# A change to a kernel

A Trainium2 kernel in raw Bass. Each change is traced through the code before it is run; then its result is given, and at the end why.

## The inputs

The reference program's inputs, by name, type and shape:

~~~text
L0_attn_x: float32 [2, 512, 512]
L0_attn_Wq: float32 [512, 512]
L0_attn_Wk: float32 [512, 128]
L0_attn_Wv: float32 [512, 128]
L0_attn_Wo: float32 [512, 512]
L0_ffn_w1q: float32 [1376, 128]
L0_ffn_a1: float32 [2, 512]
L0_ffn_b1: float32 [1376, 2]
L0_ffn_w3q: float32 [1376, 128]
L0_ffn_a3: float32 [2, 512]
L0_ffn_b3: float32 [1376, 2]
L0_ffn_w2q: float32 [512, 344]
L0_ffn_a2: float32 [2, 1376]
L0_ffn_b2: float32 [512, 2]
L1_attn_wq: float32 [512, 4096]
L1_attn_wk: float32 [512, 1024]
L1_attn_wv: float32 [512, 1024]
L1_attn_wo: float32 [4096, 512]
L1_ffn_w_gate_up: float32 [2752, 512]
L1_ffn_w_down: float32 [512, 1376]
~~~

## The kernel

This version passes the check below. Parts that the changes do not touch are left out, as marked.

~~~python
from contextlib import ExitStack
import concourse.bass as bass
from concourse import mybir
F32 = mybir.dt.float32
F32R = mybir.dt.float32r
BF16 = mybir.dt.bfloat16
ALU = mybir.AluOpType
ACT = mybir.ActivationFunctionType
AX_X = mybir.AxisListType.X
P = 128
B, T, D = 2, 512, 512
KT = D // P
NT = B * T // P
QT = T // P
# ... lines 15 to 23 stand in the diff
    RING = 3
    def __init__(self, nc, m, ctx, name, banks, folded=False, fresh=False, stats=False, first=0, count=NT, ring=RING,
                 row=None):
        sb = lambda n, shape: ctx.enter_context(nc.sbuf_tensor(f"{name}_{n}", shape, F32))
        sem = lambda n: ctx.enter_context(nc.semaphore(f"{name}_{n}"))
        self.nc, self.m, self.folded, self.fresh = nc, m, folded, fresh
        self.first, self.count, self.ring = first, count, ring
# ... lines 31 to 33 left out
        self.row = row or sb("row", [P, ring, D])
        self.bank = banks[0:ring]
# ... lines 36 to 44 left out
    def link(self, dve, ins):
        self.steps += 1
        ins.then_inc(self.chain, 1)
        dve.wait_ge(self.chain, self.steps)
# ... lines 49 to 53 left out
    def variances(self, dve):
        nc, m = self.nc, self.m
        if self.stats:
            for t in self.all_tiles():
                if self.fresh:
                    dve.wait_ge(m.x_loaded[t // 2], 16)
                last = nc.vector.bn_stats(m.stats[:, t, :], m.x[:, t, :])
            self.link(dve, last)
        for t in self.all_tiles():
            last = nc.vector.bn_aggr(self.mv[:, t, :], m.stats[:, t, :])
# ... lines 64 to 79 left out
    def parts(self, dve):
# ... lines 81 to 87 left out
    def rows(self, dve, t):
# ... lines 89 to 101 left out
    def low(self, dve, t):
        nc, m = self.nc, self.m
        dve.wait_ge(self.hi_done, t + 1)
        nc.vector.tensor_tensor(m.h_lo[:, :, self.tokens(t)],
                                self.bank[t % self.ring][:, :].rearrange("p (k n) -> p k n", k=KT),
                                m.h_hi[:, :, self.tokens(t)].bitcast(F32), ALU.subtract).then_inc(self.lo_done, 1)
        if self.folded:
            dve.wait_ge(self.f_hi_done, t + 1)
            nc.vector.tensor_tensor(m.f_lo[:, self.tokens(t)], self.fbank[t % self.ring][:, 0:P],
                                    m.f_hi[:, self.tokens(t)].bitcast(F32), ALU.subtract).then_inc(self.lo_done, 1)
# ... lines 112 to 114 left out
    def high(self, act, t):
        nc, m = self.nc, self.m
        act.wait_ge(self.turned, t + 1)
        nc.scalar.activation(m.h_hi[:, :, self.tokens(t)],
                             self.bank[t % self.ring][:, :].rearrange("p (k n) -> p k n", k=KT), ACT.Copy).then_inc(self.hi_done, 1)
        if self.folded:
            nc.scalar.activation(m.f_hi[:, self.tokens(t)], self.fbank[t % self.ring][:, 0:P],
                                 ACT.Copy).then_inc(self.f_hi_done, 1)
    def turn(self, pe, t):
# ... lines 124 to 130 left out
        for k in range(KT):
            last = nc.tensor.transpose(self.bank[t % self.ring][:, k * P:(k + 1) * P],
                                       self.row[:, t % self.ring, k * P:(k + 1) * P], m.ident[:, :])
        if self.folded:
            last = nc.tensor.transpose(self.fbank[t % self.ring][:, 0:P], self.quarter[:, t % self.ring, :], m.ident[:, :])
        last.then_inc(self.turned, 1)
    def wait(self, pe, tiles):
        pe.wait_ge(self.lo_done, self.per_tile * tiles)
NRAW = 6
NRAW_A = 5
def load_attention_piece(sp, m, inp, g, k):
    slot = k % NRAW_A
    if k > HPG + 1:
        h = HPG * g + k - HPG - 2
        sp.dma_start(m.raw[:, slot, :], inp["L1_attn_wo"][h * P:(h + 1) * P, :]).then_inc(m.loaded[slot], 16)
        return
    name, col = ("L1_attn_wk", g) if k == 0 else ("L1_attn_wv", g) if k > HPG else ("L1_attn_wq", HPG * g + k - 1)
    src = inp[name].rearrange("(k p) n -> p k n", p=P)[:, :, col * P:(col + 1) * P]
    sp.dma_start(m.raw[:, slot, :].rearrange("p (k n) -> p k n", k=KT), src).then_inc(m.loaded[slot], 16)
def feed_forward_piece(x, s, p):
    w = FF_TILES[s % len(FF_TILES)][1]
    slot = (3 * s + p) % NRAW
    if p == 2:
        return x[0:w, slot, :]
    return x[:, slot, 0:KT * w].rearrange("p (k n) -> p k n", k=KT)
def load_feed_forward_piece(sp, m, inp, s, p):
    at, w = FF_TILES[s % len(FF_TILES)]
# ... lines 158 to 164 stand in the diff
    RING = [J_CUM[i] + i for i in range(QT)]
    RING_ALL = J_ALL + QT
    S_BANK0 = [0, 1, 0, 0]
    S_BANKS = [1, 2, 4, 4]
    S_CUM = [0, 1, 3, 7]
    S_ALL = 11
    NC = 6
    V = NC - 1
    NX = NC + 1
    with ExitStack() as ctx:
        sb = lambda n, shape, dt=F32: ctx.enter_context(nc.sbuf_tensor(f"a1_{n}", shape, dt))
        ps = lambda n: ctx.enter_context(nc.psum_tensor(f"a1_{n}", [P, 512], F32))
        sem = lambda n: ctx.enter_context(nc.semaphore(f"a1_{n}"))
        w_hi, w_lo = sb("w_hi", [P, NC, KT, P], F32R), sb("w_lo", [P, NC, KT, P], F32R)
        wo_hi, wo_lo = sb("wo_hi", [P, HPG, D], F32R), sb("wo_lo", [P, HPG, D], F32R)
        p_hi, p_lo = sb("p_hi", [P, B, NC, T], F32R), sb("p_lo", [P, B, NC, T], F32R)
        raw_p = sb("raw_p", [P, 2, T])
        rot_a, rot_b = sb("rot_a", [P, 2, T]), sb("rot_b", [P, 2, T])
        prob = [sb("prob0", [P, HPG, 3 * P]), sb("prob1", [P, HPG, 4 * P])]
        pt_hi, pt_lo = sb("pt_hi", [P, 2, 512], F32R), sb("pt_lo", [P, 2, 512], F32R)
        c_hi, c_lo = sb("c_hi", [P, 2, 512], F32R), sb("c_lo", [P, 2, 512], F32R)
# ... lines 186 to 205 left out
        def _(sp):
            def load(g, k):
                n = 10 * g + k - NRAW_A
                if n >= 0:
                    if n % 10 < NC:
                        sp.wait_ge(w_ready, NC * (n // 10) + n % 10 + 1)
                    else:
                        sp.wait_ge(wo_ready, HPG * (n // 10) + n % 10 - NC + 1)
# ... lines 214 to 228 left out
        def _(pe):
# ... lines 230 to 233 left out
            def project(u, c, parts=range(KT)):
                g, b = u // 2, u % 2
                bank = projected(u, c)
# ... lines 237 to 245 left out
                for k in parts:
                    last = three(bank[:, :], w_hi[:, c, k, :], w_lo[:, c, k, :], m.h_hi[:, k, tok], m.h_lo[:, k, tok],
# ... lines 248 to 250 left out
            def turn_v(u):
                pe.wait_ge(x_read, NC * (u + 1))
                for t in range(QT):
                    last = nc.tensor.transpose(xbank[:, t * P:(t + 1) * P], raw_p[:, V % 2, t * P:(t + 1) * P],
                                               m.ident[:, :])
                last.then_inc(x_made, 1)
            def scores(u, i, bank):
                b, n, per = u % 2, (i + 1) * P, HPG // S_BANKS[i]
# ... lines 259 to 271 left out
            def turn(u, i, j):
# ... lines 273 to 277 left out
                for h in range(HPG):
                    last = nc.tensor.transpose(ring[n % 2][:, h * P:(h + 1) * P],
                                               prob[i % 2][:, h, j * P:(j + 1) * P], m.ident[:, :])
                last.then_inc(ringed, 1)
            def weigh(u, i, j):
# ... lines 283 to 290 left out
                last = three(cbank[:, :], p_hi[:, b, V, v], p_lo[:, b, V, v], pt_hi[:, n % 2, :], pt_lo[:, n % 2, :],
                             j == 0, j == i)
                last.then_inc(pt_used, 1)
            def out_project(u, i):
# ... lines 295 to 297 left out
                for h in range(HPG):
                    if u % 2 == 0 and i == 0:
                        pe.wait_ge(wo_ready, HPG * g + h + 1)
                    last = three(ring[n % 2][:, :], c_hi[:, i % 2, h * P:(h + 1) * P], c_lo[:, i % 2, h * P:(h + 1) * P],
# ... lines 302 to 382 left out
        def _(dve):
            def maxima(u, i, banks):
                per, n = HPG // S_BANKS[i], (i + 1) * P
# ... lines 386 to 392 left out
            def normalise(u, i):
                for pair in range(2):
# ... lines 395 to 398 left out
                    for h in (2 * pair, 2 * pair + 1):
                        pr = prob[i % 2][:, h, 0:(i + 1) * P]
                        last = nc.vector.tensor_scalar(pr, pr, rinv[:, i % 2, h:h + 1], None, ALU.mult)
# ... lines 402 to 505 left out
        def _(act):
            def exponentials(u, i, heads):
                per = HPG // S_BANKS[i]
# ... lines 509 to 686 left out
def project0(nc, m, wqkv, fresh):
    NQ, NKV = NG * HPG, NG
    QW, KW = NQ * HD0, NKV * HD0
    W = QW + 2 * KW
# ... lines 691 to 695 left out
    with ExitStack() as ctx:
        sb = lambda n, shape, dt=F32: ctx.enter_context(nc.sbuf_tensor(f"p0_{n}", shape, dt))
        ps = lambda n: ctx.enter_context(nc.psum_tensor(f"p0_{n}", [P, 512], F32))
        sem = lambda n: ctx.enter_context(nc.semaphore(f"p0_{n}"))
        raw_w = sb("raw_w", [P, KT, W])
        w_hi, w_lo = sb("w_hi", [P, KT, W], F32R), sb("w_lo", [P, KT, W], F32R)
# ... lines 702 to 715 left out
        def _(pe):
            ln.turn(pe, 0)
            ln.turn(pe, 1)
            for t in range(NT):
# ... lines 720 to 725 left out
                for bank, cols in ((qbank, slice(0, QW)), (kvbank, slice(QW, W))):
                    n = cols.stop - cols.start
                    for k in range(KT):
# ... lines 729 to 734 left out
                        last = nc.tensor.matmul(out, m.h_lo[:, k, h], w_hi[:, k, cols], start=False, stop=(k == KT - 1))
# ... lines 736 to 764 left out
        def _(dve):
# ... lines 766 to 777 left out
            for t in range(NT):
# ... lines 779 to 794 left out
                src = row[:, t % 2, :].rearrange("p (h s n) -> p h s n", s=2, n=half)
                dst = rot_b[:, t % 2, :].rearrange("p (h s n) -> p h s n", s=2, n=half)
                nc.vector.tensor_tensor(dst[:, :, 0, :], src[:, :, 1, :], table(m.nsin0, heads), ALU.mult)
                nc.vector.tensor_tensor(dst[:, :, 1, :], src[:, :, 0, :], table(m.sin0, heads),
                                        ALU.mult).then_inc(rotated, 1)
# ... lines 800 to 803 left out
        def _(pool):
            for k in range(KT):
                pool.wait_ge(w_hi_done, k + 1)
                nc.gpsimd.tensor_tensor(w_lo[:, k, :], raw_w[:, k, :], w_hi[:, k, :].bitcast(F32),
                                        ALU.subtract).then_inc(w_ready, 1)
            for t in range(NT):
                pool.wait_ge(rotated, t + 1)
                nc.gpsimd.tensor_tensor(rot_a[:, t % 2, :], rot_a[:, t % 2, :], rot_b[:, t % 2, :],
                                        ALU.add).then_inc(summed, 1)
                pool.wait_ge(hi_done, 2 * t + 2)
                nc.gpsimd.tensor_tensor(m.k2[:, t, :, 2:4, :], twice(rot_a[:, t % 2, QW:QW + KW]),
                                        m.k2[:, t, :, 0:2, :].bitcast(F32), ALU.subtract).then_inc(k_ready, 1)
def attend0(nc, m, wo):
    wo_v = wo.rearrange("(k p) n -> p k n", p=P)
    TICKS = J_ALL
    S_BANKS = [1, 2, 4, 4]
    S_CUM = [0, 1, 3, 7]
    S_ALL = 11
# ... lines 822 to 834 left out
    VW = HD0 + V1
    S64 = slice(64, 64 + 2 * HPG)
# ... lines 837 to 846 left out
    DRAIN = ticks.index((2 * NG, BEHIND))
    with ExitStack() as ctx:
        sb = lambda n, shape, dt=F32: ctx.enter_context(nc.sbuf_tensor(f"a0_{n}", shape, dt))
        ps = lambda n: ctx.enter_context(nc.psum_tensor(f"a0_{n}", [P, 512], F32))
# ... lines 851 to 857 stand in the diff
        prob = sb("prob", [P, NE, 512])
        p_hi, p_lo = sb("p_hi", [P, NP, 512], F32R), sb("p_lo", [P, NP, 512], F32R)
# ... lines 860 to 866 stand in the diff
        loaded, ones_set, split_set = sem("loaded"), sem("ones_set"), sem("split_set")
        qk_turned, scored, t_scored, weighed, shifted, backed = (sem(n) for n in (
            "qk_turned", "scored", "t_scored", "weighed", "shifted", "backed"))
        maxed, parted, max_rows, c_read, divided, head_ready = (sem(n) for n in (
# ... lines 871 to 876 left out
        def _(sp):
            sp.dma_start(raw_wo[:, :, :], wo_v).then_inc(loaded, 16)
        @block.tensor
        def _(pe):
# ... lines 881 to 886 left out
            def turn_qk(u, s):
                wait_qkbank()
                for r in range(QT):
# ... lines 890 to 894 left out
                    last = nc.tensor.transpose(qkbank[0:64, r * P:(r + 1) * P],
                                               x.bitcast(F32).rearrange("p s n -> p (s n)"), m.ident[:, :])
                last.then_inc(qk_turned, 1)
                count["turned"] += 1
# ... lines 899 to 910 stand in the diff
            def turned_scores(mm):
# ... lines 912 to 923 stand in the diff
                                            start=False, stop=True)
                last.then_inc(t_scored, 1)
            def weigh(mm):
# ... lines 927 to 939 left out
            def turn_back(u, i):
# ... lines 941 to 944 left out
                for h in range(HPG):
                    last = nc.tensor.transpose(hbank[:, h * VW:(h + 1) * VW], head_t[0:VW, n % 2, h * P:(h + 1) * P],
                                               m.ident[0:VW, 0:VW])
                last.then_inc(backed, 1)
# ... lines 949 to 962 left out
            def turn_tile(t):
# ... lines 964 to 968 left out
                for k in range(KT):
                    heads = slice(k * P // HD0, (k + 1) * P // HD0)
                    last = nc.tensor.transpose(turned[t % 2][:, k * P:(k + 1) * P],
                                               head[:, t, heads, :].rearrange("p h n -> p (h n)"), m.ident[:, :])
                last.then_inc(c_turned, 1)
            def project_tile(t):
# ... lines 975 to 980 left out
                for k in range(KT):
# ... lines 982 to 984 left out
                    last = nc.tensor.matmul(out, c_lo[:, t % 2, k, :], wo_hi[:, k, :], start=False, stop=(k == KT - 1))
# ... lines 986 to 998 left out
        def _(dve):
            def maxima(u, i, bank):
                per, n, e = HPG // S_BANKS[i], (i + 1) * P, S_ALL * u + S_CUM[i] + bank
# ... lines 1002 to 1005 left out
            def part_maxima(u, i):
                n = QT * u + i
                hi, lo = slice(64, 64 + HPG), slice(64 + HPG, 64 + 2 * HPG)
# ... lines 1009 to 1038 left out
            def add_parts(u, i):
                n = QT * u + i
                dve.wait_ge(divided, 3 * n + 2)
                nc.vector.tensor_tensor(head_sum[:, n % 2, :, :], head_view()[:, :, 0:HD0], head_sum[:, n % 2, :, :],
                                        ALU.add).then_inc(divided, 1)
            def divide(u, i):
                g, t, n = u // 2, (u % 2) * QT + i, QT * u + i
                dve.wait_ge(divided, 3 * n + 3)
                nc.vector.tensor_tensor(head[:, t, HPG * g:HPG * (g + 1), :], head_sum[:, n % 2, :, :],
                                        rsum[:, n % 2, :].unsqueeze(2).to_broadcast([P, HPG, HD0]),
                                        ALU.mult).then_inc(head_ready, 1)
# ... lines 1050 to 1064 left out
            def low(t):
                dve.wait_ge(c_hi_done, t + 1)
                nc.vector.tensor_tensor(c_lo[:, t % 2, :, :], turned[t % 2][:, :].rearrange("p (k n) -> p k n", k=KT),
                                        c_hi[:, t % 2, :, :].bitcast(F32), ALU.subtract).then_inc(c_ready, 1)
            nc.vector.memset(split[:, :], 0.0).then_inc(split_set, 1)
            for at in ticks[:DRAIN]:
                tick(*at)
            low(0)
            low(1)
            for at in ticks[DRAIN:]:
                tick(*at)
            for t in range(NT):
# ... lines 1077 to 1079 left out
                nc.vector.tensor_tensor(m.x[:, t, :], score[t % NS][:, :], m.x[:, t, :], ALU.add).then_inc(added, 1)
# ... lines 1081 to 1083 left out
        def _(act):
            def read_qk(u, s):
                act.wait_ge(qk_turned, TU * u + s + 1)
                if s == 0:
                    if u >= 2:
# ... lines 1089 to 1094 stand in the diff
                    to = q_rows[0:64, s - 1, :, :]
                    src = qkbank[0:64, :].rearrange("p (h n) -> p h n", h=HPG)
                nc.scalar.activation(to, src, ACT.Copy).then_inc(qk_read, 1)
            def exponentials(mm):
# ... lines 1099 to 1102 left out
            def high(mm):
# ... lines 1104 to 1106 left out
                nc.scalar.activation(p_hi[:, mm % NP, :], prob[:, mm % NE, :], ACT.Copy).then_inc(p_hi_done, 1)
            for u, k in ticks:
# ... lines 1109 to 1115 left out
                if u == 0 and k < KT:
                    act.wait_ge(loaded, 16)
                    nc.scalar.activation(wo_hi[:, k, :], raw_wo[:, k, :], ACT.Copy).then_inc(wo_hi_done, 1)
            for t in range(NT):
                act.wait_ge(c_turned, t + 1)
                if t >= 2:
                    act.wait_ge(projected, t - 1)
                nc.scalar.activation(c_hi[:, t % 2, :, :], turned[t % 2][:, :].rearrange("p (k n) -> p k n", k=KT),
# ... lines 1124 to 1130 stand in the diff
                    pool.wait_ge(weighed, mm - NP + 1)
                nc.gpsimd.tensor_tensor(p_lo[:, mm % NP, :], prob[:, mm % NE, :], p_hi[:, mm % NP, :].bitcast(F32),
                                        ALU.subtract).then_inc(p_ready, 1)
                if 2 <= mm < 2 + KT:
                    k = mm - 2
                    pool.wait_ge(wo_hi_done, k + 1)
# ... lines 1137 to 1165 stand in the diff
        out = [ps(f"out{k}") for k in range(QT)]
        gbank, ubank, tbank = [ps("gbank0"), ps("gbank1")], ps("ubank"), ps("tbank")
        ln = LayerNorm(nc, m, ctx, "n1", out, folded=True, fresh=fresh, ring=2)
        next_ln = LayerNorm(nc, m, ctx, "n2a", [gbank[1]], count=QT, ring=1, row=ln.row)
# ... lines 1170 to 1172 left out
        loaded_a, loaded_b, loaded_w, loaded_d = (sem(n) for n in ("loaded_a", "loaded_b", "loaded_w", "loaded_d"))
        s_hi_done, s_lo_done, stacked, chain = (sem(n) for n in ("split_hi", "split_lo", "stacked", "chain"))
        t_made, t_read, gated, upped, silued, prodded, summed, z_hi_done, z_ready = (sem(n) for n in (
            "t_made", "t_read", "gated", "upped", "silued", "prodded", "summed", "z_hi_done", "z_ready"))
# ... lines 1177 to 1185 stand in the diff
        wl = ROW[2][1]
        splits.append((d_raw[0:wl, 2, :], d_hi[0:wl, 2, :], d_lo[0:wl, 2, :]))
        ALL = len(splits)
# ... lines 1189 to 1196 stand in the diff
                sp.dma_start(d_raw[0:w, r, :], inp["L0_w2_t"][at:at + w, :]).then_inc(loaded_d, 16)
            for n, (at, w) in enumerate(tiles):
                sp.dma_start(a2[0:w, n, :], inp["L0_a2"][at:at + w, :]).then_inc(loaded_d, 16)
            if ahead:
                for k in range(NRAW_A):
                    load_attention_piece(sp, m, inp, 0, k)
        @block.scalar
        def _(act):
            ln.roots(act)
            for n, (raw, hi, _) in enumerate(splits):
# ... lines 1207 to 1210 left out
                if n == 1:
                    act.wait_ge(loaded_b, 48)
                if n == 3:
                    act.wait_ge(loaded_w, 16)
                if n == ALL - 2:
                    act.wait_ge(loaded_d, 16 * (NR + NM))
                nc.scalar.activation(hi, raw, ACT.Copy).then_inc(s_hi_done, 1)
# ... lines 1218 to 1224 left out
            def z_high(b, r):
                w = ROW[r][1]
                act.wait_ge(summed, 3 * (NR * b + r) + 3)
                if b:
                    act.wait_ge(downed, 1)
                nc.scalar.activation(z_hi[0:w, r, :], quarters[0:w, (NR * b + r) % 2, :], ACT.Copy).then_inc(z_hi_done, 1)
            for b in range(B):
                for n in range(NM):
# ... lines 1233 to 1235 left out
                    if b and n == 1:
                        z_high(0, NR - 1)
# ... lines 1238 to 1241 left out
                    if n % 4 == 1 and n >= 4:
                        z_high(b, n // 4 - 1)
            z_high(B - 1, NR - 1)
        @block.gpsimd
# ... lines 1246 to 1251 stand in the diff
                z = NR * b + r
                pool.wait_ge(prodded, k + 1)
                q = quarters[0:w, (NR * b + r) % 2, :]
                if c == 1:
                    if z >= 2:
                        pool.wait_ge(z_ready, z - 1)
                    nc.gpsimd.tensor_tensor(q, prod[0:w, (k - 1) % 3, :], prod[0:w, k % 3, :], ALU.add).then_inc(summed, 1)
                elif c:
                    pool.wait_ge(summed, 3 * z + c - 1)
                    nc.gpsimd.tensor_tensor(q, q, prod[0:w, k % 3, :], ALU.add).then_inc(summed, 1)
            def z_low(b, r):
                z, w = NR * b + r, ROW[r][1]
                pool.wait_ge(z_hi_done, z + 1)
                nc.gpsimd.tensor_tensor(z_lo[0:w, r, :], quarters[0:w, (NR * b + r) % 2, :], z_hi[0:w, r, :].bitcast(F32),
                                        ALU.subtract).then_inc(z_ready, 1)
            for b in range(B):
# ... lines 1268 to 1271 left out
        @block.vector
        def _(dve):
            steps = [0]
            def link(ins):
# ... lines 1276 to 1285 stand in the diff
                if t + 1 < QT:
                    ln.rows(dve, t + 1)
                ln.low(dve, t)
            def t_stack(b):
                dve.wait_ge(t_made, b + 1)
# ... lines 1291 to 1303 stand in the diff
                dve.wait_ge(upped, k + 1)
                if k >= 3:
                    dve.wait_ge(t2_made, k - 2)
                    j = k - 3
                    done = 3 * (j // 4) + max(j % 4, 1)
                    dve.wait_ge(summed, done)
                nc.vector.tensor_tensor(prod[0:w, k % 3, :], act_g[0:w, k % 2, :], ubank[0:w, :],
                                        ALU.mult).then_inc(prodded, 1)
            def add_out(b, t):
                xt = m.x[:, QT * b + t, :]
                dve.wait_ge(downed, QT * b + t + 1)
                nc.vector.tensor_tensor(xt, out[t][:, :], xt, ALU.add).then_inc(added, 1)
                if b == 0:
# ... lines 1317 to 1323 stand in the diff
                    multiply(b, n)
                    if b == 0 and 1 <= n <= QT:
                        ln.low(dve, QT - 1 + n)
                    if b == 0 and n < QT:
                        ln.rows(dve, QT + n)
# ... lines 1329 to 1335 stand in the diff
                        add_out(0, 2 * (n - 3))
                        add_out(0, 2 * (n - 3) + 1)
                    if ahead and b and n == FIRST - 2:
                        dve.wait_ge(stats_made, QT)
# ... lines 1340 to 1344 left out
                    if ahead and b and 0 <= n + 1 - FIRST < QT:
                        next_ln.rows(dve, n + 1 - FIRST)
            t2_stack(B - 1)
# ... lines 1348 to 1350 left out
        def _(pe):
            def three(to, l_hi, l_lo, r_hi, r_lo, start, stop):
# ... lines 1353 to 1355 left out
            def down_rank(b):
                tok = slice(b * T, (b + 1) * T)
                for k in range(KT):
                    last = three((tbank, out[QT - 1])[b][0:64, :], a_hi[:, k, :], a_lo[:, k, :], m.h_hi[:, k, tok],
                                 m.h_lo[:, k, tok], k == 0, k == KT - 1)
                last.then_inc(t_made, 1)
# ... lines 1362 to 1364 left out
            pe.wait_ge(s_lo_done, 1)
            down_rank(0)
            def up_base(b, n, second):
                at, w = tiles[n]
                k = NM * b + n
                bank = ubank if second else gate(b, k)
                tok = slice(b * T, (b + 1) * T)
                if second and k >= 1:
# ... lines 1373 to 1379 stand in the diff
                k = NM * b + n
                bank = ubank if second else gate(b, k)
# ... lines 1382 to 1389 stand in the diff
                pe.wait_ge(prodded, k + 1)
                if n == 0:
                    pe.wait_ge(t2_read if b else t_read, 1)
                nc.tensor.matmul(tbank[0:S3, :], a2[0:w, n, :], prod[0:w, k % 3, :], start=(n == 0),
                                 stop=(n == NM - 1)).then_inc(t2_made, 1)
            def down(b, r):
                w = ROW[r][1]
                pe.wait_ge(z_ready, NR * b + r + 1)
                for t in range(QT):
                    if b and r == 0:
                        pe.wait_ge(added, t + 1)
                    if not b and r == 0 and t == QT - 1:
                        pe.wait_ge(t_read, 2)
                    tok = slice(t * P, (t + 1) * P)
                    three(out[t][:, :], z_hi[0:w, r, tok], z_lo[0:w, r, tok], d_hi[0:w, r, :], d_lo[0:w, r, :],
                          r == 0, False)
            def finish(b):
                pe.wait_ge(t2_read, b + 1)
                pe.wait_ge(stacked, 2)
# ... lines 1409 to 1411 left out
            pe.wait_ge(s_lo_done, 3 + NWS)
            for b in range(B):
                for n in range(NM):
# ... lines 1415 to 1428 left out
                    if n == 0 and b == 0:
                        pe.wait_ge(s_lo_done, ALL)
# ... lines 1431 to 1444 left out
def feed_forward1(nc, m, inp, fresh, x_out):
    tiles = FF_TILES
    NM = len(tiles)
    piece = feed_forward_piece
    with ExitStack() as ctx:
        sb = lambda n, shape, dt=F32: ctx.enter_context(nc.sbuf_tensor(f"f1_{n}", shape, dt))
        ps = lambda n: ctx.enter_context(nc.psum_tensor(f"f1_{n}", [P, 512], F32))
        sem = lambda n: ctx.enter_context(nc.semaphore(f"f1_{n}"))
        raw = m.raw
        w_hi, w_lo = sb("w_hi", [P, NRAW, 512], F32R), sb("w_lo", [P, NRAW, 512], F32R)
# ... lines 1455 to 1485 left out
        def _(pe):
# ... lines 1487 to 1490 left out
            def up(s, p):
                b, w = s // NM, tiles[s % NM][1]
                bank = (gbank, ubank)[p][s % 2]
# ... lines 1494 to 1496 left out
                hi, lo = piece(w_hi, s, p), piece(w_lo, s, p)
                for k in range(KT):
                    tok = slice(b * T, (b + 1) * T)
                    last = three(bank[0:w, :], hi[:, k, :], lo[:, k, :], m.h_hi[:, k, tok], m.h_lo[:, k, tok],
                                 k == 0, k == KT - 1)
                last.then_inc((gated, upped)[p], 1)
            def down(s):
# ... lines 1504 to 1506 left out
                hi, lo = piece(w_hi, s, 2), piece(w_lo, s, 2)
                for t in range(QT):
# ... lines 1509 to 1511 left out
                    last = three(out[t][:, :], z_hi[0:w, s % 2, tok], z_lo[0:w, s % 2, tok], hi, lo, n == 0, n == NM - 1)
# ... lines 1513 to 1597 left out
def program(nc, inp, out, phases=("attn0", "ffn0", "attn1", "ffn1")):
    with ExitStack() as ctx:
        sb = lambda n, shape, dt=F32: ctx.enter_context(nc.sbuf_tensor(n, shape, dt))
        sem = lambda n: ctx.enter_context(nc.semaphore(n))
# ... lines 1602 to 1612 left out
        with nc.Block() as block:
            @block.sync
            def _(sp):
                for to, of in ((m.ident, "c_ident"), (m.mask, "c_mask"), (m.mask_t, "c_mask_t"), (m.own, "c_own")):
                    sp.dma_start(to[:, :], inp[of]).then_inc(m.fetched, 16)
                for k in range(NT // 2):
                    sp.dma_start(m.x[:, 2 * k:2 * k + 2, :], x_in[:, 2 * k:2 * k + 2, :]).then_inc(m.x_loaded[k], 16)
            @block.vector
            def _(dve):
                dve.wait_ge(m.fetched, m.fetched_all)
                for to, of in ((m.ident_b, m.ident), (m.mask_b, m.mask), (m.mask_t_b, m.mask_t)):
                    nc.vector.tensor_copy(to[:, :], of[:, :]).then_inc(cast, 1)
        def stage(name):
            scope = ExitStack()
            return scope, lambda n, shape, dt=F32: scope.enter_context(nc.sbuf_tensor(n, shape, dt)), name == phases[0]
# ... lines 1628 to 1648 left out
        if "attn1" in phases:
            scope, ssb, fresh = stage("attn1")
            with scope:
                m.cos1, m.sin1 = ssb("cos1", [P, T]), ssb("sin1", [P, T])
                m.cos1_in, m.sin1_in = inp["c_cos1"], inp["c_sin1"]
                attention1(nc, m, inp, fresh, "ffn1" in phases)
        if "ffn1" in phases:
            scope, ssb, fresh = stage("ffn1")
            with scope:
                feed_forward1(nc, m, inp, fresh, x_out)
            return
        stored = sem("stored")
        with nc.Block() as block:
            @block.sync
            def _(sp):
                sp.dma_start(x_out, m.x[:, :, :]).then_inc(stored, 16)
                sp.wait_ge(stored, 16)
class Memory:
    pass
def laid_out(inputs):
    import numpy as np
    a = {n: np.asarray(v) for n, v in inputs.items()}
# ... lines 1671 to 1688 stand in the diff
def constants():
    import numpy as np
    ident = np.eye(P, dtype=np.float32)
    key, query = np.arange(P)[None, :], np.arange(P)[:, None]
    mask = np.where(key > query, np.float32(-1e30), np.float32(0))
    row, h = np.arange(P)[:, None], np.arange(HPG)[None, :]
# ... lines 1695 to 1701 stand in the diff
    inv = 1.0 / 500000.0 ** (np.arange(0, HD1, 2, dtype=np.float64) / HD1)
    wavelen = 2.0 * np.pi / inv
    low_wl, high_wl = 1024 / 1.0, 1024 / 4.0
    smooth = (1024 / wavelen - 1.0) / (4.0 - 1.0)
    scaled = np.where(wavelen > low_wl, inv / 8.0, inv)
    mid = (wavelen <= low_wl) & (wavelen >= high_wl)
    scaled = np.where(mid, (1 - smooth) * inv / 8.0 + smooth * inv, scaled).astype(np.float32)
    f1 = (pos[:, None] * scaled[None, :]).T
    return {
        "c_ident": ident,
        "c_mask": mask,
        "c_mask_t": np.ascontiguousarray(mask.T),
        "c_own": own,
        "c_pick": pick,
        "c_cos0": np.ascontiguousarray(np.cos(f0)),
        "c_sin0": np.ascontiguousarray(np.sin(f0)),
        "c_nsin0": np.ascontiguousarray(-np.sin(f0)),
# ... lines 1719 to 1734 left out
~~~

## The check

Each version is built for the chip and then run in the instruction-level simulator with its race detector on. The run must end, and the outputs must be finite and agree with the reference within bounds. A version can fail by a data race, a semaphore race, a deadlock, NaN or inf, wrong values, a read of memory that it has not written, or a refusal by the build. The simulator fills memory that was never written with NaN and refuses most reads of bytes that still belong to an earlier tile. The race detector takes semaphore waits and drains, with what follows from them, as order. Queue order serves between TensorE's matmuls and transposes, except in the row-tile case below; on another engine it does not order a compute instruction's write after an earlier compute instruction's read, whatever the distance. It also counts as data races, when nothing orders them, two engines on one PSUM bank and 32-partition quadrant, reads included; two matmuls from different row tiles of one tiling mode into one bank and quadrant; and two Pool instructions in which different Q7 cores both read or both write the same 16 partitions, the cores being counted from each operand's start partition. A wait on an engine's compute instruction covers its earlier compute instructions. Most reads of SBUF or PSUM bytes last written under another tensor's name are refused, padding included.

## Change 1, to the kernel above

~~~diff
--- before.py
+++ after.py
@@ -15,9 +15,12 @@
 NG, HPG = 8, 4
 HD0, HD1 = 16, 128
 FF = 1376
+FQP = -(-(FF // 4) // P) * P
+FH = 4 * FQP
 R = 2
 EPS = 1e-5
-FF_TILES = [(at, min(P, FF - at)) for at in range(0, FF, P)]
+FFP = -(-FF // P) * P
+FF_TILES = [(at, P) for at in range(0, FFP, P)]
 J_CUM = [0, 1, 3, 6]
 J_ALL = 10
 class LayerNorm:
@@ -158,7 +161,7 @@
     if p == 2:
         src = inp["L1_down_t"][at:at + w, :]
     else:
-        src = inp["L1_gate_up_t"].rearrange("(k p) n -> p k n", p=P)[:, :, FF * p + at:FF * p + at + w]
+        src = inp["L1_gate_up_t"].rearrange("(k p) n -> p k n", p=P)[:, :, FFP * p + at:FFP * p + at + w]
     sp.dma_start(feed_forward_piece(m.raw, s, p), src).then_inc(m.loaded[(3 * s + p) % NRAW], 16)
 def attention1(nc, m, inp, fresh, ahead):
     scale = float(HD1) ** -0.5
@@ -851,7 +854,7 @@
         sem = lambda n: ctx.enter_context(nc.semaphore(f"a0_{n}"))
         raw_wo = sb("raw_wo", [P, KT, D])
         wo_hi, wo_lo = sb("wo_hi", [P, KT, D], F32R), sb("wo_lo", [P, KT, D], F32R)
-        k_rows = sb("k_rows", [P, B, T], F32R)
+        k_rows, k_plain = sb("k_rows", [P, B, T], F32R), sb("k_plain", [P, B, T], F32R)
         q_rows = sb("q_rows", [P, QT, HPG, P], F32R)
         nmax = sb("nmax", [P, QT, HPG])
         split = sb("split", [P, P])
@@ -860,7 +863,7 @@
         head_t = sb("head_t", [P, 2, 512])
         rsum, head_sum = sb("rsum", [P, 2, HPG]), sb("head_sum", [P, 2, HPG, HD0])
         head = sb("head", [P, NT, NG * HPG, HD0])
-        c_hi, c_lo = sb("c_hi", [P, 2, KT, P], F32R), sb("c_lo", [P, 2, KT, P], F32R)
+        c_hi, c_lo = q_rows[:, 0:2, :, :], q_rows[:, 2:4, :, :]
         score = [ps(f"score{k}") for k in range(NS)]
         turned = [ps("turned0"), ps("turned1")]
         qkbank, hbank, cbank = ps("qkbank"), ps("hbank"), ps("cbank")
@@ -899,12 +902,14 @@
             def scores(u, i, bank):
                 per, n, e = HPG // S_BANKS[i], (i + 1) * P, S_ALL * u + S_CUM[i] + bank
                 pe.wait_ge(qk_read, TU * u + i + 2)
+                if e == 0:
+                    pe.wait_ge(ones_set, 3)
                 if e >= NS:
                     pe.wait_ge(maxed, e - NS + 1)
                 out = score[e % NS]
                 for h in range(per):
-                    nc.tensor.matmul(out[:, h * n:(h + 1) * n], q_rows[0:64, i, bank * per + h, :],
-                                     k_rows[0:64, u % 2, 0:n], start=(h == 0), stop=False)
+                    nc.tensor.matmul(out[:, h * n:(h + 1) * n], q_rows[:, i, bank * per + h, :],
+                                     k_plain[:, u % 2, 0:n], start=(h == 0), stop=False)
                 diagonal = out[:, 0:per * n].rearrange("p (h n) -> p h n", h=per)[:, :, i * P:n]
                 nc.tensor.matmul(diagonal, m.ident_b[:, :], m.mask_b[:, :].unsqueeze(1).to_broadcast([P, per, P]),
                                  start=False, stop=True).then_inc(scored, 1)
@@ -912,12 +917,10 @@
                 u, i, j = pair(mm)
                 if j == 0:
                     pe.wait_ge(max_rows, QT * u + i + 1)
-                if mm == 0:
-                    pe.wait_ge(ones_set, 1)
                 if mm >= 2:
                     pe.wait_ge(exped, mm - 1)
                 out = turned[mm % 2][:, :].rearrange("p (h n) -> p h n", h=HPG)
-                last = nc.tensor.matmul(out, k_rows[0:S64.stop, u % 2, j * P:(j + 1) * P], q_rows[0:S64.stop, i, :, :],
+                last = nc.tensor.matmul(out, k_rows[:, u % 2, j * P:(j + 1) * P], q_rows[:, i, :, :],
                                         start=True, stop=(j < i))
                 if j == i:
                     last = nc.tensor.matmul(out, m.ident_b[:, :], m.mask_t_b[:, :].unsqueeze(1).to_broadcast([P, HPG, P]),
@@ -1089,6 +1092,7 @@
                         act.wait_ge(t_scored, TICKS * (u - 1))
                     to = k_rows[0:64, u % 2, :]
                     src = qkbank[0:64, :]
+                    nc.scalar.activation(k_plain[0:64, u % 2, :], src, ACT.Copy)
                 else:
                     if u >= 1:
                         act.wait_ge(t_scored, TICKS * (u - 1) + J_CUM[s - 1] + s)
@@ -1124,7 +1128,9 @@
                                      ACT.Copy).then_inc(c_hi_done, 1)
         @block.gpsimd
         def _(pool):
-            nc.gpsimd.memset(k_rows[S64, :, :].bitcast(F32), 1.0).then_inc(ones_set, 1)
+            nc.gpsimd.memset(k_plain[64:P, :, :].bitcast(F32), 0.0).then_inc(ones_set, 1)
+            nc.gpsimd.memset(q_rows[64:P, :, :, :].bitcast(F32), 0.0).then_inc(ones_set, 1)
+            nc.gpsimd.memset(k_rows[64:P, :, :].bitcast(F32), 1.0).then_inc(ones_set, 1)
             for mm in range(TICKS * 2 * NG):
                 pool.wait_ge(p_hi_done, mm + 1)
                 if mm >= NP:
@@ -1137,29 +1143,28 @@
                     nc.gpsimd.tensor_tensor(wo_lo[:, k, :], raw_wo[:, k, :], wo_hi[:, k, :].bitcast(F32),
                                             ALU.subtract).then_inc(wo_ready, 1)
 def feed_forward0(nc, m, inp, fresh, ahead):
-    FQ = FF // 4
-    ROW = [(0, 128), (128, 128), (256, FQ - 256)]
+    ROW = [(at, P) for at in range(0, FQP, P)]
     NR = len(ROW)
     S3 = 3 * R
-    tiles = [(FQ * c + ROW[r][0], ROW[r][1]) for r in range(NR) for c in range(4)]
+    tiles = [(FQP * c + ROW[r][0], ROW[r][1]) for r in range(NR) for c in range(4)]
     NM = len(tiles)
     with ExitStack() as ctx:
         sb = lambda n, shape, dt=F32: ctx.enter_context(nc.sbuf_tensor(f"f0_{n}", shape, dt))
         ps = lambda n: ctx.enter_context(nc.psum_tensor(f"f0_{n}", [P, 512], F32))
         sem = lambda n: ctx.enter_context(nc.semaphore(f"f0_{n}"))
-        w_raw, w_hi, w_lo = sb("w_raw", [P, 2 * FF]), sb("w_hi", [P, 2 * FF], F32R), sb("w_lo", [P, 2 * FF], F32R)
+        w_raw, w_hi, w_lo = sb("w_raw", [P, 2 * FH]), sb("w_hi", [P, 2 * FH], F32R), sb("w_lo", [P, 2 * FH], F32R)
         d_raw, d_hi, d_lo = sb("d_raw", [P, NR, D]), sb("d_hi", [P, NR, D], F32R), sb("d_lo", [P, NR, D], F32R)
         a_raw, a_hi, a_lo = sb("a_raw", [P, KT, 64]), sb("a_hi", [P, KT, 64], F32R), sb("a_lo", [P, KT, 64], F32R)
         a2 = sb("a2", [P, NM, S3])
-        b_raw, b_hi, b_lo = sb("b_raw", [64, FF]), sb("b_hi", [64, FF], F32R), sb("b_lo", [64, FF])
-        b_st = sb("b_st", [64, FF], F32R)
-        e_raw, e_hi, e_lo = sb("e_raw", [S3, D]), sb("e_hi", [S3, D], F32R), sb("e_lo", [S3, D])
-        e_st = sb("e_st", [S3, D], F32R)
-        pick = sb("pick", [64, 4])
+        b_raw, b_hi, b_lo = sb("b_raw", [P, FH]), sb("b_hi", [P, FH], F32R), sb("b_lo", [P, FH])
+        b_st = [sb("b_st0", [P, FH], F32R), sb("b_st1", [P, FH], F32R)]
+        e_raw, e_hi, e_lo = (x[64:64 + S3, 0:D] for x in (b_raw, b_hi, b_lo))
+        e_st = sb("e_st", [P, D], F32R)
+        pick = sb("pick", [P, 8])
         t_raw, t_hi, t_lo = sb("t_raw", [64, T]), sb("t_hi", [64, T], F32R), sb("t_lo", [64, T])
-        t_st = sb("t_st", [64, B, T], F32R)
-        s_raw, s_hi, s_lo = sb("s_raw", [S3, T]), sb("s_hi", [S3, T], F32R), sb("s_lo", [S3, T])
-        s_st = sb("s_st", [S3, 2, T], F32R)
+        t_st = sb("t_st", [P, B, T], F32R)
+        s_raw, s_hi, s_lo = t_raw[0:S3, :], t_hi[0:S3, :], t_lo[0:S3, :]
+        s_st = sb("s_st", [P, 2, T], F32R)
         act_g, prod = sb("act_g", [P, 2, T]), sb("prod", [P, 3, T])
         quarters = sb("quarters", [P, 2, T])
         z_hi, z_lo = sb("z_hi", [P, NR, T], F32R), sb("z_lo", [P, NR, T], F32R)
@@ -1177,9 +1182,9 @@
         t2_made, t2_read, downed, added = (sem(n) for n in ("t2_made", "t2_read", "downed", "added"))
         block = ctx.enter_context(nc.Block())
         splits = [(a_raw[:, :, :], a_hi[:, :, :], a_lo[:, :, :])]
-        splits += [(b_raw[:, :], b_hi[:, :], b_lo[:, :]), (e_raw[:, :], e_hi[:, :], e_lo[:, :])]
+        splits += [(b_raw[0:64, :], b_hi[0:64, :], b_lo[0:64, :]), (e_raw, e_hi, e_lo)]
         NWS = 4
-        wc = 2 * FF // NWS
+        wc = 2 * FH // NWS
         for k in (0, 2, 1, 3):
             splits.append(tuple(x[:, k * wc:(k + 1) * wc] for x in (w_raw, w_hi, w_lo)))
         splits.append((d_raw[:, 0:2, :], d_hi[:, 0:2, :], d_lo[:, 0:2, :]))
@@ -1189,8 +1194,8 @@
         @block.sync
         def _(sp):
             sp.dma_start(a_raw[:, :, :], inp["L0_a13"].rearrange("(k p) n -> p k n", p=P)).then_inc(loaded_a, 16)
-            sp.dma_start(b_raw[:, :], inp["L0_b13"]).then_inc(loaded_b, 16)
-            sp.dma_start(e_raw[:, :], inp["L0_b2"]).then_inc(loaded_b, 16)
+            sp.dma_start(b_raw[0:64, :], inp["L0_b13"]).then_inc(loaded_b, 16)
+            sp.dma_start(e_raw, inp["L0_b2"]).then_inc(loaded_b, 16)
             sp.dma_start(pick[:, :], inp["c_pick"]).then_inc(loaded_b, 16)
             sp.dma_start(w_raw[:, :], inp["L0_w13_t"]).then_inc(loaded_w, 16)
             for r, (at, w) in enumerate(ROW):
@@ -1246,6 +1251,8 @@
         def _(pool):
             for n, (raw, hi, lo) in enumerate(splits):
                 pool.wait_ge(s_hi_done, n + 1)
+                if n == 2 or n == 3:
+                    pool.wait_ge(s_lo_done, n)
                 nc.gpsimd.tensor_tensor(lo, raw, hi.bitcast(F32), ALU.subtract).then_inc(s_lo_done, 1)
             def add_quarter(b, n):
                 k, r, c, w = NM * b + n, n // 4, n % 4, tiles[n][1]
@@ -1276,10 +1283,14 @@
                 steps[0] += 1
                 ins.then_inc(chain, 1)
                 dve.wait_ge(chain, steps[0])
-            def stack(to, hi, lo, tmp, cols):
-                n = tmp.shape[0]
-                link(nc.vector.tensor_scalar(tmp, lo, pick[0:n, cols + 1:cols + 2], None, ALU.mult))
-                return nc.vector.scalar_tensor_tensor(to, hi.bitcast(F32), pick[0:n, cols:cols + 1], tmp, ALU.mult, ALU.add)
+            def stack(to, hi, lo, tmp, cols, at=0):
+                rows = slice(at, at + tmp.shape[0])
+                link(nc.vector.tensor_scalar(tmp, lo, pick[rows, cols + 1:cols + 2], None, ALU.mult))
+                return nc.vector.scalar_tensor_tensor(to, hi.bitcast(F32), pick[rows, cols:cols + 1], tmp, ALU.mult, ALU.add)
+            for x in (b_st[0], b_st[1], t_st):
+                nc.vector.memset(x[64:P].bitcast(F32), 0.0)
+            nc.vector.memset(e_st[:, :].bitcast(F32), 0.0)
+            link(nc.vector.memset(s_st[:, :, :].bitcast(F32), 0.0))
             ln.scales(dve)
             ln.rows(dve, 0)
             for t in range(QT):
@@ -1291,13 +1302,13 @@
                 link(nc.vector.tensor_scalar(t_raw[:, :], (tbank, out[QT - 1])[b][0:64, :], 0.5, None, ALU.mult))
                 link(nc.vector.tensor_copy(t_hi[:, :], t_raw[:, :]))
                 link(nc.vector.tensor_tensor(t_lo[:, :], t_raw[:, :], t_hi[:, :].bitcast(F32), ALU.subtract))
-                stack(t_st[:, b, :], t_hi[:, :], t_lo[:, :], t_raw[:, :], 0).then_inc(t_read, 1)
+                stack(t_st[0:64, b, :], t_hi[:, :], t_lo[:, :], t_raw[:, :], 0).then_inc(t_read, 1)
             def t2_stack(b):
                 dve.wait_ge(t2_made, NM * (b + 1))
-                link(nc.vector.tensor_scalar(s_raw[:, :], tbank[0:S3, :], 0.5, None, ALU.mult))
-                link(nc.vector.tensor_copy(s_hi[:, :], s_raw[:, :]))
-                link(nc.vector.tensor_tensor(s_lo[:, :], s_raw[:, :], s_hi[:, :].bitcast(F32), ALU.subtract))
-                stack(s_st[:, b, :], s_hi[:, :], s_lo[:, :], s_raw[:, :], 0).then_inc(t2_read, 1)
+                link(nc.vector.tensor_scalar(s_raw, tbank[0:S3, :], 0.5, None, ALU.mult))
+                link(nc.vector.tensor_copy(s_hi, s_raw))
+                link(nc.vector.tensor_tensor(s_lo, s_raw, s_hi.bitcast(F32), ALU.subtract))
+                stack(s_st[0:S3, b, :], s_hi, s_lo, s_raw, 0).then_inc(t2_read, 1)
             def multiply(b, n):
                 k, w = NM * b + n, tiles[n][1]
                 dve.wait_ge(silued, k + 1)
@@ -1317,7 +1328,8 @@
                     dve.wait_ge(added, t + 1)
                     nc.vector.bn_stats(m.stats[:, t, :], xt).then_inc(stats_made, 1)
             dve.wait_ge(s_lo_done, 3)
-            stack(b_st[:, :], b_hi[:, :], b_lo[:, :], b_raw[:, :], 2).then_inc(stacked, 1)
+            link(stack(b_st[0][0:64, :], b_hi[0:64, :], b_lo[0:64, :], b_raw[0:64, :], 4))
+            stack(b_st[1][0:64, :], b_hi[0:64, :], b_lo[0:64, :], b_raw[0:64, :], 6).then_inc(stacked, 1)
             t_stack(0)
             for b in range(B):
                 for n in range(NM):
@@ -1329,7 +1341,7 @@
                     if b == 0 and n == QT + 1:
                         t_stack(1)
                     if b == 0 and n == QT + 2:
-                        stack(e_st[:, :], e_hi[:, :], e_lo[:, :], e_raw[:, :], 2).then_inc(stacked, 1)
+                        stack(e_st[0:S3, :], e_hi, e_lo, e_raw, 2, 64).then_inc(stacked, 1)
                     if b and n == 0:
                         t2_stack(0)
                     if b and n in (3, 4):
@@ -1373,7 +1385,7 @@
                     pe.wait_ge(prodded, k)
                 if not second and k >= 2:
                     pe.wait_ge(silued, k if b else k - 1)
-                cols = slice(FF * second + at, FF * second + at + w)
+                cols = slice(FH * second + at, FH * second + at + w)
                 three(bank[0:w, :], w_hi[:, cols], w_lo[:, cols], m.f_hi[:, tok], m.f_lo[:, tok], True, False)
             def up_lora(b, n, second):
                 at, w = tiles[n]
@@ -1382,8 +1394,7 @@
                 if k == 0:
                     pe.wait_ge(t_read, 1)
                     pe.wait_ge(stacked, 1)
-                rows = slice(32 * second, 32 * second + S3)
-                nc.tensor.matmul(bank[0:w, :], b_st[rows, at:at + w], t_st[rows, b, :], start=False,
+                nc.tensor.matmul(bank[0:w, :], b_st[second][:, at:at + w], t_st[:, b, :], start=False,
                                  stop=True).then_inc(upped if second else gated, 1)
             def lora_down(b, n):
                 k, w = NM * b + n, tiles[n][1]
@@ -1671,18 +1682,25 @@
     same = ["L0_attn_x", "L0_attn_Wo", "L1_attn_wq", "L1_attn_wk", "L1_attn_wv", "L1_attn_wo"]
     out = {n: np.ascontiguousarray(a[n]) for n in same}
     out["L0_qkv"] = np.concatenate([a["L0_attn_Wq"], a["L0_attn_Wk"], a["L0_attn_Wv"]], axis=1)
-    out["L1_gate_up_t"] = np.ascontiguousarray(a["L1_ffn_w_gate_up"].T)
-    out["L1_down_t"] = np.ascontiguousarray(a["L1_ffn_w_down"].T)
-    out["L0_w13_t"] = np.ascontiguousarray(np.concatenate([a["L0_ffn_w1q"], a["L0_ffn_w3q"]], axis=0).T)
-    out["L0_w2_t"] = np.ascontiguousarray(a["L0_ffn_w2q"].T)
+    def filled(x, parts, width):
+        x = np.ascontiguousarray(x).reshape(parts, -1, x.shape[-1])
+        gap = np.zeros((parts, width - x.shape[1], x.shape[2]), x.dtype)
+        return np.concatenate([x, gap], axis=1).reshape(parts * width, x.shape[2])
+    out["L1_gate_up_t"] = np.ascontiguousarray(filled(a["L1_ffn_w_gate_up"], 2, FFP).T)
+    out["L1_down_t"] = filled(a["L1_ffn_w_down"].T, 1, FFP)
+    w1, w3 = filled(a["L0_ffn_w1q"], 4, FQP), filled(a["L0_ffn_w3q"], 4, FQP)
+    out["L0_w13_t"] = np.ascontiguousarray(np.concatenate([w1, w3], axis=0).T)
+    out["L0_w2_t"] = filled(a["L0_ffn_w2q"].T, 1, FQP)
+    b1, b3 = filled(a["L0_ffn_b1"], 4, FQP), filled(a["L0_ffn_b3"], 4, FQP)
+    a2 = filled(a["L0_ffn_a2"].T, 4, FQP)
     def stack(first, second, axis):
         shape = list(first.shape)
         shape[axis] = 32 - 3 * R
         gap = np.zeros(shape, first.dtype)
         return np.concatenate([first] * 3 + [gap] + [second] * 3 + [gap], axis=axis)
     out["L0_a13"] = stack(a["L0_ffn_a1"].T, a["L0_ffn_a3"].T, 1)
-    out["L0_b13"] = stack(a["L0_ffn_b1"].T, a["L0_ffn_b3"].T, 0)
-    out["L0_a2"] = np.concatenate([a["L0_ffn_a2"].T] * 3, axis=1)
+    out["L0_b13"] = stack(b1.T, b3.T, 0)
+    out["L0_a2"] = np.concatenate([a2] * 3, axis=1)
     out["L0_b2"] = np.concatenate([a["L0_ffn_b2"].T] * 3, axis=0)
     out.update(constants())
     return out
@@ -1695,7 +1713,10 @@
     own = ((row == 64 + h) | (row == 64 + HPG + h)).astype(np.float32)
     one, lora = np.float32(1), np.arange(32) // R
     rows = np.stack([(lora == 0) | (lora == 2), lora == 1, lora <= 1, lora == 2], axis=1)
-    pick = np.concatenate([rows, rows], axis=0) * one
+    first = np.concatenate([rows[:, 2:4], 0 * rows[:, 2:4]], axis=0)
+    second = np.concatenate([0 * rows[:, 2:4], rows[:, 2:4]], axis=0)
+    pick = np.concatenate([np.concatenate([rows, rows], axis=0), first, second], axis=1)
+    pick = np.concatenate([pick, pick], axis=0).astype(np.float32)
     pos = np.arange(T, dtype=np.float32)
     inv0 = (np.float32(1) / np.float32(500000.0) ** (np.arange(0, HD0, 2, dtype=np.float32) / np.float32(HD0)))
     f0 = (pos[:, None] * inv0.astype(np.float32)[None, :]).astype(np.float32).reshape(QT, P, HD0 // 2).transpose(1, 0, 2)
~~~

### Trace

1. The diff in order.
 - Constants: FF = 1376, so FQP = 384, FH = 1536, FFP = 1408. FF_TILES becomes 11 tiles of 128 (the last was 96).
 - `load_feed_forward_piece`: gate/up column base moves to FFP.
 - attend0: new `k_plain`; `c_hi`, `c_lo` become views of `q_rows`; `scores` and `turned_scores` contract 128 rows; the `ones_set` wait moves and becomes 3; one ACT copy and two Pool memsets are added.
 - feed_forward0: padded tiles; `b_st` becomes two tensors; `e_*` become rows 64:70 of `b_*`; `s_*` become rows 0:6 of `t_*`; `b_st`, `t_st`, `e_st`, `s_st` span 128 rows; DVE memsets and two Pool self-waits are added.
 - Host: `filled`, a wider `pick`.

2. Do the padded layouts agree? `filled(w1, 4, 384)` takes 4 parts of 344 rows to 4 of 384, so 1536; two of these transposed give 3072 columns = 2*FH = `w_raw`. b1 goes to (1536, 2); `stack` on axis 0 gives 6+26+6+26 = 64 rows of 1536, which is `b_raw[0:64, :]`. a2 is (1536, 6). Tile n starts at 384*c + 128*r; the largest is 384*3+256 = 1408, ending at 1536. w2 is padded to 384 rows, ROW has 3 entries, d_raw has NR = 3. Position p of quarter c stays position p, so the quarter sum still adds matching entries. Padded gate and up values are 0, their product is 0 and the padded w2 rows are 0. For layer 1, 2*1408 columns and 1408 down rows match FFP*p + at, ending at 2816. Shapes agree.

3. `pick` is 64x8: columns 0-3 as before, 4:6 `first`, 6:8 `second`, then doubled to 128 rows. `stack(..., 4)` multiplies lo by column 5 and hi by column 4: nonzero only in rows 0:32. Column 6 serves rows 32:64. With `t_st[0:64]` unchanged, `b_st[0]` selects the w1 half and `b_st[1]` the w3 half, as rows 0:6 and 32:38 did. The e stack uses pick[64:70] columns 2 and 3, which equal rows 0:6 of the old table. Values hold.

4. Are rows 64:128 written before PE reads them? `for x in (b_st[0], b_st[1], t_st): nc.vector.memset(x[64:P]...)`, then e_st whole, s_st whole, the last inside `link`. The chain wait covers the earlier four. The later DVE writes to e_st[0:S3] and s_st[0:S3] come after that wait. `up_lora` at k == 0 waits `t_read` 1 and `stacked` 1, both DVE increments after the memsets. `finish` waits `t2_read` b+1 and `stacked` 2. Its matmul lines are left out; on either 6 or 128 rows the bytes are written and the extra rows are zero.

5. b stacks: is b_raw, as tmp, overwritten under a reader? The first stack's final op reads b_raw; the outer `link(...)` waits for it before the second stack's tensor_scalar writes b_raw. ACT and Pool reads of b_raw and b_hi are behind `dve.wait_ge(s_lo_done, 3)`, since Pool's split waits `s_hi_done`. The e stack at n = 6 writes `e_raw`, rows 64:70, disjoint from 0:64, its split readers covered by the same wait.

6. s_raw aliases t_raw[0:6]: can `t2_stack(0)` overwrite what `t_stack(1)` still reads? DVE queue order does not cover a write after a read. t_stack(1) ends at b = 0, n = 5 with an unlinked scalar_tensor_tensor reading t_hi and t_raw. At n = QT+2 = 6 the e stack runs `link(nc.vector.tensor_scalar(...))`, and the wait on that instruction covers earlier DVE ones. t2_stack(0) comes at b = 1, n = 0, later. That link closes it. t2_stack(1) waits `t2_made` 24; `lora_down` at b = 1, n = 0 waits `t2_read` 1, so the first t2 stack has finished. t_stack(0) to t_stack(1): multiply waits `upped`, behind the PE wait on `t_read` 1.

7. Operand legality of the e stack: hi, tmp and pick all start at partition 64; only the output starts at 0. The Trainium skill's Vector hang condition needs two SBUF tensor inputs starting in different quadrants; these share one. An output quadrant that differs from that of the last output into the same memory merely makes an instruction held.

8. Pool cores in the splits: split 0 covers 128 partitions, so cores 4-7 serve 64-127. Split 2 starts at 64, where core 0 is counted for 64:70. The Trainium skill says successive Pool instructions are no barrier between cores. `if n == 2 or n == 3: pool.wait_ge(s_lo_done, n)` makes split 2 follow splits 0 and 1, and split 3 follow split 2. The semaphore has one incrementer and the values 2 and 3 are already due, so no cycle forms.

9. The attend0 memsets start at 64, all on cores 0-3, consistent among themselves. The next Pool op, p_lo, runs over 128 partitions behind `p_hi_done` 1. That needs the ACT high, hence exp, hence `t_scored`, hence PE after `scores` with e == 0, which waits `ones_set` 3. All three memsets are done by then. The removed wait in turned_scores is replaced: turned scores need `max_rows`, produced from scores, and PE is past the wait.

10. `k_plain`: the ACT copy precedes the k_rows copy carrying `qk_read`; that increment covers it. Reuse at u >= 2 waits `t_scored` 10*(u-1), for u = 2 all ten of unit 0, and PE's scores of unit 0 came earlier. scores now also reads q_rows[64:128]: times k_plain zeros, so 0 while finite. Rows 64:72 hold max parts, finite, or the memset 0. Is the max-row write of (u, i) unordered with scores(u, i)? The maxima derive from those scores, so it follows them. scores(u+1, i) waits qk_read, whose ACT copy waited t_scored 10*u + J_CUM[i] + i + 1, past turned_scores(u, i), which had waited max_rows. The exact max-row write lines are left out. In turned_scores rows 72:128 give 1.0 times 0.

11. `c_hi`/`c_lo` over q_rows: shapes [P, 2, HPG, P] with HPG = KT = 4 match, dtype F32R. Can ACT write c_hi while PE still reads q_rows? The c_hi loop stands after ACT's whole `for u, k in ticks` loop, whose exponentials consume every turned score (their wait lines are left out, yet exp reads the turned banks). So all 160 turned scores, and the scores before them, are complete. DVE's c_lo write waits `c_hi_done` t+1, which follows. `low(0)` before `ticks[DRAIN:]` has no new wait, so no new cycle. The bytes keep the name q_rows, so no foreign-name read.

12. Space: attend0 adds 4096 bytes and drops 8192. feed_forward0 adds 3840 + 1920 + 6784 + 16 and drops 6144 + 6144: +272 bytes per partition. The total cannot be formed, but growth is small.

13. Weighing: no fault has been followed to a failure. The riskiest new access is the s_raw/t_raw alias, closed by the e stack's `link` at n = 6; next is c_hi over q_rows, closed by ACT finishing its ticks first. Remaining doubt lies in left-out lines. The forecast is that the version passes.

Verdict before the run: it passes the check (chance of passing: 86 in 100).

### Result

The version passed the check.

## Why change 1 passed

A near version failed with a data race:

~~~text
RaceCondition: Serialization hazard (Pool instruction with Q7 core 4 reading SBUF partitions 64-79 then Pool instruction with Q7 core 0 reading SBUF partitions 64-79): the earlier instruction is Pool instruction #193 and engine Pool is only synchronized with Pool instructions through #192 when the current instruction issues; two Q7 cores both reading, or both writing, the same 16 SBUF partitions at the same time can corrupt data and hang the Pool engine (seen on trn2 hardware). Make the Pool engine wait for the earlier instruction's completion before it issues the current one.
Earlier instruction:
[cut]
~~~

From that version to this one:

~~~diff
--- before.py
+++ after.py
@@ -1252,4 +1252,6 @@
             for n, (raw, hi, lo) in enumerate(splits):
                 pool.wait_ge(s_hi_done, n + 1)
+                if n == 2 or n == 3:
+                    pool.wait_ge(s_lo_done, n)
                 nc.gpsimd.tensor_tensor(lo, raw, hi.bitcast(F32), ALU.subtract).then_inc(s_lo_done, 1)
             def add_quarter(b, n):
~~~

The weak place is the Pool split loop. `e_raw, e_hi, e_lo = (x[64:64 + S3, 0:D] ...)` makes split 2 start at partition 64, where core 0 serves partitions 64-79. Splits 0 and 3 span 128 partitions, where core 4 serves them. Split 1 covers 0:64 and does not touch them.

The near version lacks only `if n == 2 or n == 3:` and `pool.wait_ge(s_lo_done, n)`. Its message names core 4 reading 64-79, then core 0. That order fits split 0 followed by split 2; the pair is likely, since the lines that would name the two instructions are cut. Waiting for `s_lo_done` 2 at n = 2 completes splits 0 and 1. Waiting for 3 at n = 3 completes split 2 before the reverse pair; the near version lacks that wait too, but its message shows only the first pair.

`s_hi_done` cannot serve: ACT increments it and has by then waited, directly or through another engine, for no Pool split, so it says nothing about an earlier one. The rule comes from the check and the message; the Trainium skill's GPSIMD page adds that consecutive Pool instructions are no barrier between cores. In the earlier kernel `e_raw` was its own tensor starting at partition 0, so core 0 served the low partitions throughout the split loop.

On a chip. No chip run of this version is shown, and a pass in the simulator leaves that open.

The trace in hindsight. The forecast was right. Step 8 decided it: it counts core 0 for 64:70 and core 4 for 64-79 of a full-height split, and closes both neighbouring pairs with the added wait. 

Step 13 ranks the `s_raw` alias and `c_hi` over `q_rows` as riskiest, while the near run shows the split cores to be the tight place. Steps 4, 10 and 11 lean on left-out lines: the `finish` matmuls, the max-row write and the waits of `exponentials`. The pass settles those doubts for the check, and that the space total fits.

To carry over. When an operand of a Pool instruction is moved to another start partition, recount the Q7 cores against the Pool instructions before and after it. Where two cores both read or both write the same 16 partitions, look for a wait or an explicit drain from which it follows for Pool that the earlier Pool instruction is complete.
